# A change to a kernel

A Trainium2 kernel in Tile. Each change is traced through the code before it is run; then its result is given, and at the end why.

## The kernel

This version passes the check below. Parts that the changes do not touch are left out, as marked.

~~~python
from contextlib import ExitStack
from functools import partial
import concourse.bass as bass
import concourse.tile as tile
from concourse import mybir
from concourse.masks import make_identity
from concourse._compat import with_exitstack
FP = mybir.dt.float32
FR = mybir.dt.float32r
BF = mybir.dt.bfloat16
HF = mybir.dt.float16
U32 = mybir.dt.uint32
# ... lines 13 to 17 left out
PSUM = bass.MemoryType.PSUM
DRAM = bass.MemoryType.DRAM
P = 128
LN_EPS = 1e-5
NORM_EPS = 1e-12
MASK_SCALE = 1e16
# ... lines 24 to 27 left out
DENSE = 6
LEAD = 3
HEAD = 3
WHOLE = (6, 6, 6, 6, 6, 6, 4, 4, 4, 4, 4, 4, 3, 3, 3, 4, 4, 4, 3, 3, 3, 0)
CHUNKS = (0, 10, 9, 8, 7, 7, 7, 7, 7, 6, 6, 6, 6, 6, 6, 5, 5, 5, 5, 5, 5, 2)
# ... lines 33 to 52 left out
):
    nc = tc.nc
    N, D = x.shape
    H, _, DK = wk_d.shape
    NT = (N + P - 1) // P
    NFULL = N // P
    TAIL = N - NFULL * P
# ... lines 60 to 62 left out
    UNIT = 4
    assert N % UNIT == 0
    assert all(CHUNKS[m] + NCD <= max(CHUNKS) + 1 for m in range(DENSE, NFULL))
    NCH = 8 * ((max(CHUNKS) + 7) // 8)
    NCA = max(CHUNKS)
    NCL = max(CHUNKS[LEAD:])
    def rows(t):
        return min(P, N - t * P)
    def dense_of(m):
        return WHOLE[m]
    def alone(m):
        return DENSE <= m < NFULL
    const = ctx.enter_context(tc.tile_pool(name="const", bufs=1))
    dram = ctx.enter_context(tc.tile_pool(name="dram", bufs=1, space=DRAM))
    ident = const.tile([P, P], FP, name="ident")
    make_identity(nc, ident)
    ones = const.tile([P, P], FP, name="ones")
    nc.gpsimd.memset(ones, 1.0)
    eps = const.tile([P, 1], FP, name="eps")
    nc.gpsimd.memset(eps, LN_EPS)
    x1 = [dram.tile([P, D], FP, name=f"x1_{t}") for t in range(NT)]
    x2 = [dram.tile([P, D], FP, name=f"x2_{t}") for t in range(NT)]
    hid = dram.tile([N + 1, D], FP, name="hid")
    hidr = dram.tile([N + 1 - HEAD * P, D], FP, name="hidr")
    y = dram.tile([N, D], FP, name="y")
    h0d = dram.tile([N + 1, D], FP, name="h0d")
    g1d = dram.tile([N + 1, D], FP, name="g1d")
    g2d = dram.tile([N + 1, D], FP, name="g2d")
    listed = [dram.tile([P, max(CHUNKS[m], 1), rows(m)], FP, name=f"lst_{m}") for m in range(NT)]
    nonzero = [
        dram.tile([P, dense_of(m) + CHUNKS[m], rows(m)], U8, name=f"nz_{m}") for m in range(NT)
    ]
    GROUP, QUAD = 3, P // 4
    NGROUP = (NT + GROUP - 1) // GROUP
    WIDE, LOW = (N - HEAD * P) // 4, DENSE * P // 2
    assert N % 4 == 0 and BLK < WIDE < BLK + P and LOW + P <= BLK
    def layout(g):
        first = (dense_of(g * GROUP) if g < NT // GROUP else DENSE) * P
# ... lines 101 to 110 stand in the diff
    idx_g = const.tile([P, NT - 1, NCH], U32, name="idx_g")
    def index_g(m):
        return idx_g[:, m - 1, :]
    rdeg = const.tile([P, NT], FP, name="rdeg")
    diag_c, self_w = (const.tile([P, NT], FP, name=name) for name in ("diag_c", "self_w"))
    nc.gpsimd.memset(diag_c, 0.0)
    ones_b = const.tile([P, 1], BF, name="ones_b")
    nc.gpsimd.memset(ones_b, 1.0)
    adj_units = bass.AP(adj_t.tensor, 0, [[UNIT, N * N // UNIT], [1, UNIT]])
# ... lines 120 to 128 left out
    def load_w(pool, src, name, first=None):
        w = pool.tile([P, NCD, D], FP, name=name)
        if first:
            first(w)
        nc.sync.dma_start(out=w, in_=src.rearrange("(c p) k -> p c k", p=P))
        return w
    def norm(pool, xt, n, dst, func=AF.Identity, keep=None):
# ... lines 136 to 140 left out
        nc.scalar.activation(rstd[:n], mv[:n, 1:2], AF.Sqrt, bias=eps[:n])
        nc.vector.reciprocal(rstd[:n], rstd[:n])
        shift = keep[1] if keep else pool.tile([P, 1], FP, name="shift")
        nc.vector.tensor_scalar(
            shift[:n], mv[:n, 0:1], rstd[:n], -1.0, op0=ALU.mult, op1=ALU.mult
        )
        nc.scalar.activation(dst[:n], xt[:n], func, scale=rstd[:n], bias=shift[:n])
    def transpose_relu(psum, hn, n, dst):
        pt = psum.tile([P, NCD, P], FP, name="pt")
        for c in range(NCD):
            nc.tensor.transpose(pt[:, c, :n], hn[:n, c * P : (c + 1) * P], ident[:n, :n])
        nc.scalar.activation(dst, pt[:, :, :n], AF.Relu)
    def split_b(hi, lo, s, v, scale=1.0):
        nc.scalar.activation(hi, v, AF.Copy, scale=UP * scale)
        if scale == 1.0:
            nc.vector.tensor_tensor(lo, v, hi.bitcast(FP), ALU.subtract)
        else:
            nc.vector.scalar_tensor_tensor(
                lo, v, scale, hi.bitcast(FP), op0=ALU.mult, op1=ALU.subtract
            )
        nc.vector.scalar_tensor_tensor(
            s, lo.bitcast(FP), SHIFT, hi.bitcast(FP), op0=ALU.mult, op1=ALU.add
        )
        nc.scalar.activation(lo, lo.bitcast(FP), AF.Copy, scale=-SHIFT)
    def split_w(pool, raw, tag, first=None):
        w = [pool.tile([P, NCD, D], FR, name=f"{tag}{i}") for i in range(3)]
        for c in range(NCD):
            if first:
                first(w[0][:, c, :])
# ... lines 170 to 173 left out
    with tc.tile_pool(name="l0_slab", bufs=2) as slabs, tc.tile_pool(
        name="l0_h", bufs=1
    ) as hp, tc.tile_pool(name="l0_w", bufs=2) as wp, tc.tile_pool(
        name="l0_acc", bufs=2, space=PSUM
    ) as ps_acc, tc.tile_pool(name="l0_small", bufs=1, space=PSUM) as ps_small, tc.tile_pool(
        name="l0_list", bufs=3, space=PSUM
    ) as ps_list, tc.tile_pool(name="l0_tr", bufs=1, space=PSUM) as ps_tr, tc.tile_pool(
        name="l0_y", bufs=1, space=PSUM
    ) as ps_y:
        zero = wp.tile([1, D], FP, name="xt", bufs=3)
        nc.gpsimd.memset(zero, 0.0)
        for gd in (h0d, g1d, g2d, hid):
# ... lines 186 to 191 stand in the diff
            nc.gpsimd.memset(counts[:, i, i : i + 1], 1.0)
        ahead_of = hp.tile([P, P], FP, name="ahead_of")
        nc.vector.memset(ahead_of, 0.0)
        for d in range(QUAD, P, QUAD):
            nc.vector.tensor_add(ahead_of[:, d:], ahead_of[:, d:], ident[:, : P - d])
        off_diag = hp.tile([P, P], BF, name="off_diag")
        nc.vector.tensor_scalar(off_diag, ident, -1.0, 1.0, op0=ALU.mult, op1=ALU.add)
        kept = hp.tile([P, 2, NT], FP, name="kept")
        diag = hp.tile([P, NT], FP, name="diag")
        nc.vector.memset(diag, 0.0)
        place_i = hp.tile([P, NCH], I32, name="place_i")
        nc.gpsimd.iota(place_i, pattern=[[P, NCH]], base=1, channel_multiplier=1)
        places = hp.tile([P, NCH], FP, name="places")
        nc.vector.tensor_copy(places, place_i)
        pending, pending_c = [], []
        def in_slab():
            return slabs.tile([P, N], FP, name="ar", bufs=3).bitcast(HF)
        def count(masks):
            ms = list(masks)
            r, g = len(ms), NGROUP if ms[0] == 0 else ms[0] // GROUP
            first, wide, low = layout(g)
            lows, wides = (ps_list.tile([P, BLK], FP, name="list") for _ in range(2))
            def fill(bank, at, b, c0, w):
                for i, m in enumerate(ms):
                    n = rows(m)
                    nc.tensor.matmul(
                        bank[b * QUAD : (b + 1) * QUAD, at : at + w],
                        counts[:n, m % GROUP, :],
# ... lines 220 to 223 left out
            near_w = min(wide, BLK)
            for b in range(4):
                fill(wides, 0, b, first + b * wide, near_w)
                if wide > BLK:
                    fill(lows, LOW, b, first + b * wide + BLK, wide - BLK)
            for b in range(2):
                fill(lows, 0, b, b * low, low)
            t = hp.tile([P, WIDE], BF, name="counts4")[:, :wide]
            nc.scalar.copy(t[:, :near_w], wides[:, :near_w])
            if wide > BLK:
                nc.scalar.copy(t[:, BLK:], lows[:, LOW : LOW + wide - BLK])
            tl = hp.tile([P, LOW], BF, name="counts2")[: 2 * QUAD, :low]
            nc.scalar.copy(tl, lows[: 2 * QUAD, :low])
            for dst, src in ((cnt_l[g, : 2 * QUAD, :low], tl), (cnt_b[g, :, :wide], t)):
# ... lines 238 to 241 left out
        def degrees():
            total = in_slab()[: (NGROUP + 1) * GROUP, :N].bitcast(BF)
            for g in range(NGROUP + 1):
                load_counts(g, GROUP, total[g * GROUP : (g + 1) * GROUP])
            deg = ps_list.tile([P, NT], FP, name="list")
            for t in range(NT):
                n = rows(t)
                nc.tensor.matmul(
                    deg[:n, t : t + 1],
                    total[:, t * P : t * P + n],
                    ones_b[: (NGROUP + 1) * GROUP],
# ... lines 253 to 255 left out
            has = wp.tile([P, NT], FP, name="has", bufs=1)
            nc.vector.tensor_scalar(has, diag, 0.0, None, op0=ALU.not_equal)
            nc.vector.tensor_tensor(rdeg[:, :NFULL], deg[:, :NFULL], has[:, :NFULL], ALU.add)
            nc.vector.reciprocal(rdeg[:, :NFULL], rdeg[:, :NFULL])
            if TAIL:
                nc.vector.reciprocal(rdeg[:TAIL, NFULL:], deg[:TAIL, NFULL:])
            nc.vector.scalar_tensor_tensor(
                self_w[:, :NFULL],
                diag_c[:, :NFULL],
                0.0,
                rdeg[:, :NFULL],
                op0=ALU.not_equal,
                op1=ALU.mult,
            )
            nc.vector.tensor_scalar_mul(diag_c, diag_c, EPS12)
        def load_counts(g, r, dst):
            behind_w, wide, low = layout(g)
            for num, w, first, src in ((2, low, 0, cnt_l), (4, wide, behind_w, cnt_b)):
                nc.sync.dma_start(
                    out=dst[:, first : first + num * w].rearrange("i (b w) -> i b w", b=num),
                    in_=src[g, : num * QUAD, :w].rearrange("(b i) w -> i b w", b=num)[:r],
# ... lines 277 to 283 stand in the diff
            )
            ahead = ps_list.tile([P, BLK], FP, name="list")
# ... lines 286 to 292 stand in the diff
            r = m % GROUP + 1
            first = dense_of(m) * P
            total = both[QUAD : QUAD + r, :N].bitcast(BF)
            rank = both[:r, :N]
            load_counts(m // GROUP, r, total)
            nc.vector.tensor_scalar_min(rank[:, first:], total[:, first:], 1.0)
# ... lines 299 to 337 stand in the diff
                c = slice(c0, c0 + 8)
                at = wp.tile([P, 8], U32, name="found")
                nc.vector.max_index(at, want[:, c], ranks)
                nc.vector.tensor_scalar(
                    index_g(m)[:, c],
                    at,
                    float(N - first),
                    float(first),
# ... lines 346 to 370 stand in the diff
            for t in ts:
                h0[t] = hp.tile([P, D], FP, name=f"h{t}")
                nc.sync.dma_start(out=h0[t][: rows(t)], in_=x[span(t)])
        def norm_h0(ts):
            for t in ts:
                n = rows(t)
                keep = [kept[:, i, t : t + 1] for i in range(2)]
                norm(wp, h0[t], n, h0[t], AF.Relu, keep)
# ... lines 379 to 387 left out
        def value_weights():
            wvo = hp.tile([P, NCD, D], FP, name="wvo")
            wvt = wset.tile([P, NCD, D], FP, name="wa2")
            for r in range(NCD):
                pt = ps_tr.tile([P, NCD, P], FP, name="pt")
                for c in range(NCD):
                    for k in range(0, P, DK):
                        head = wv[:, (r * P + k) // DK, c, :]
                        nc.tensor.matmul(
                            pt[k : k + DK, c, :], head, ident, start=True, stop=True
# ... lines 398 to 414 left out
        def score_bound(last):
            sq = hp.tile([P, 2], FP, name="sq")
            for i, wqk in enumerate(scores):
                behind(sq[:1, i : i + 1], last)
                nc.scalar.activation(wqk, wqk, AF.Square, accum_out=sq[:, i : i + 1])
            tot = ps_small.tile([P, P], FP, name="rb")
            nc.tensor.matmul(tot[:, :2], ones, sq, start=True, stop=True)
            nc.scalar.copy(sq, tot[:, :2])
            nc.vector.tensor_mul(sq[:, 0:1], sq[:, 0:1], sq[:, 1:2])
            limit = (SCORE_MAX * float(DK) ** 0.5 / D) ** 2
            over = bad[:1, BAD_BOUND : BAD_BOUND + 1]
            nc.vector.tensor_scalar(over, sq[:1, 0:1], limit, None, op0=ALU.is_lt)
            nc.vector.tensor_scalar(over, over, -1.0, 1.0, op0=ALU.mult, op1=ALU.add)
        FIRST = list(range(LEAD, LEAD + GROUP))
        ZERO = list(range(LEAD))
        LATE = FIRST + ZERO
        masks, row, slab = {}, {}, {}
        def load_slab(m):
            n = rows(m)
            if m in slab:
# ... lines 435 to 469 stand in the diff
                picked = wp.tile([P, P], FP, name="dg")
                d = diag[:, m : m + 1]
                nc.vector.scalar_tensor_tensor(
                    picked, ar[:, cols], 1.0, ident, op0=ALU.mult, op1=ALU.mult, accum_out=d
                )
                others = ps_list.tile([P, BLK], FP, name="list")
                nc.tensor.matmul(others[:, :1], sgn[:, cols], ones_b, start=True, stop=True)
                nc.vector.scalar_tensor_tensor(
                    diag_c[:, m : m + 1], others[:, :1], 0.0, d, op0=ALU.is_equal, op1=ALU.mult
                )
            masks[m], row[m] = sgn, (rn, deg, cnt)
        def row_sum(m):
            n = rows(m)
            ar = slab[m]
            rn, deg, cnt = row[m]
            rsum = wp.tile([P, 1], FP, name="rsum")
            nc.scalar.activation(ar[:n], ar[:n], AF.Copy, accum_out=rsum[:n])
            nc.vector.scalar_tensor_tensor(
                deg[:n], cnt[:n], rn[:n], rsum[:n], op0=ALU.mult, op1=ALU.add
            )
            nc.vector.reciprocal(deg[:n], deg[:n])
        def attended(m):
            n = rows(m)
# ... lines 493 to 509 stand in the diff
            for c0 in range(0, num, NCL):
                k = min(NCL, num - c0)
                ac = slabs.tile([P, NCL, P], FP, name="ac", bufs=3)
                for c in range(k):
                    nc.gpsimd.indirect_dma_start(
# ... lines 515 to 520 stand in the diff
                    )
                if m < LEAD:
                    nc.gpsimd.dma_start(out=listed[m][:, c0 : c0 + k], in_=ac[:, :k, :n])
            gathers[m] = ac[:, :k, :n]
        def gather_rows(m):
            gs = []
            for c in range(CHUNKS[m]):
                g = hp.tile([P, D], FP, name=f"h{DENSE + gather_slot[0] % NGG}")
# ... lines 529 to 541 left out
        tiles_r = list(range(DENSE, NFULL))
        in_order = [list(range(t, min(t + PIECE0, NFULL))) for t in range(0, NFULL, PIECE0)]
        dense_last = [tiles_r[i : i + PIECE0] for i in range(0, len(tiles_r), PIECE0)]
        if TAIL:
            in_order.append([NFULL])
            dense_last.append([NFULL])
# ... lines 548 to 551 left out
            at = slabs.tile([P, PIECE0, P], FP, name="at", bufs=3)
            nc.sync.dma_start(
                out=at[:k, : len(ts), :n],
                in_=adj_t[
                    ts[0] * P : ts[0] * P + k * len(ts), m * P : m * P + n
                ].rearrange("(t p) m -> p t m", p=k),
            )
            return at, k
# ... lines 560 to 569 stand in the diff
                    a,
                    0.0,
                    rb[:k, :n].unsqueeze(1).to_broadcast([k, num, n]),
                    op0=ALU.is_gt,
                    op1=ALU.mult,
                )
                nc.vector.tensor_tensor(inc, inc, a, ALU.add)
            pairs = []
            if m >= LEAD:
                ts = tiles_d[: dense_of(m)]
# ... lines 580 to 582 left out
            for ts in pieces:
                at, k = blocks.pop(m) if m in blocks else load_block(m, ts)
                d = (slice(0, k), slice(0, len(ts)), slice(0, n))
                inc = slabs.tile([P, PIECE0, P], FP, name="inc", bufs=3)
                add_head(inc[d], at[d], k, len(ts))
                pairs += [(inc[:k, i, :n], h0[t][:k]) for i, t in enumerate(ts)]
            if alone(m):
                c = diag_c[:, m : m + 1]
                by = wp.tile([P, 3], FP, name="by")
# ... lines 592 to 598 stand in the diff
                ac, gs = gathers.pop(m)
                pending.append(lambda: nc.sync.dma_start(out=listed[m], in_=ac))
                inc = slabs.tile([P, NCL, P], FP, name="incl")[:, : CHUNKS[m], :n]
                add_head(inc, ac, P, CHUNKS[m])
                nc.vector.tensor_tensor(
                    ac[:1, 0, :1], ac[:1, 0, :1], inc[:1, 0, :1], ALU.min
                )
                pairs += [(inc[:, c, :], g) for c, g in enumerate(gs)]
            return pairs
        order_n = ZERO[:1] + FIRST + ZERO[1:] + list(range(LEAD + GROUP, NT))
        normed, near, far = [0], [LEAD], [LEAD]
        listable = set()
        todo = []
        def do_next(num=1):
            for job in todo[:num]:
# ... lines 614 to 618 left out
            del todo[:num]
            if todo and todo[0].func is search and todo[0].args[0] not in ranks_of:
                load_ranks(todo[0].args[0])
        def stats_to(m):
            while normed[0] <= order_n.index(m):
# ... lines 624 to 630 left out
                if t == 0 or t % GROUP == GROUP - 1 or t >= NT - 2:
                    last_block = count(masks)
                    if t not in ZERO:
                        if dense_of(t):
# ... lines 635 to 641 left out
                if t in LATE:
                    slab.pop(t)
# ... lines 644 to 646 left out
        def gathers_to(m):
# ... lines 648 to 650 left out
            while far[0] <= min(m, near[0] - 1):
                gather_rows(far[0])
                far[0] += 1
        def after(m, hn):
# ... lines 655 to 659 left out
            hT = hTs.pop(m)
# ... lines 661 to 702 left out
        for m in range(NT):
# ... lines 704 to 706 left out
            if m + 2 < NT and m + 2 >= LEAD and dense_of(m + 2):
                blocks[m + 2] = load_block(m + 2, tiles_d[: min(dense_of(m + 2), PIECE0)])
# ... lines 709 to 712 left out
            pairs = incs.pop(m)
# ... lines 714 to 724 left out
            if m:
                after(m - 1, hns.pop(m - 1))
            xt = xs.pop(m)
            nc.vector.scalar_tensor_tensor(
                xt[:n], acc[:n], row.pop(m)[1][:n], xt[:n], op0=ALU.mult, op1=ALU.add
# ... lines 730 to 738 left out
            if 0 <= step < len(LATE):
                load_slab(LATE[step])
            if 0 < step <= len(LATE):
                count_signs(LATE[step - 1], xt[:1, :1])
                attended(LATE[step - 1])
# ... lines 744 to 751 left out
                for t in range(1, LEAD):
                    gather_adj(t)
            if m == NT // 2 + 3:
                wr = load_w(wset, w1_d, "wr", lambda w: behind(w[:1, 0, :1], xt[:1, :1]))
            if m == NT // 2 + 5:
                w1 = split_w(
                    wset, wr, "wa", lambda w: behind(w[:1, :1], xt[:1, :1])
# ... lines 759 to 769 stand in the diff
    wp = short.enter_context(tc.tile_pool(name="wp", bufs=2))
    ps_a = short.enter_context(tc.tile_pool(name="ps_a", bufs=2, space=PSUM))
    ps_t = short.enter_context(tc.tile_pool(name="ps_t", bufs=2, space=PSUM))
    ps_p = short.enter_context(tc.tile_pool(name="ps_p", bufs=1, space=PSUM))
    NGG = 8
    NSLOT = NT - 2
    order_m = list(range(NFULL))
    if TAIL:
        order_m.insert(NFULL // 2, NFULL)
    order_2 = order_m[:1] + order_m[HEAD:] + order_m[1:HEAD]
    x3_last = dram.tile([P, D], FP, name="x3_last")
# ... lines 781 to 786 left out
    def sum_banks(dst, main, mixed, n):
        nc.scalar.activation(dst[:n], main[:n], AF.Copy, scale=1.0 - EPS12)
        nc.vector.scalar_tensor_tensor(
            dst[:n], mixed[:n], EPS12, dst[:n], op0=ALU.mult, op1=ALU.add
# ... lines 791 to 798 left out
    def relu_parts(v, n):
        pt = ps_t.tile([P, NCD, P], FP, name="pt")
        for c in range(NCD):
            turn(
                nc.tensor.transpose(pt[:, c, :n], v[:n, c * P : (c + 1) * P], ident[:n, :n])
            )
        hi, lo, s = (
            wp.tile([P, NCD, P], FR, name=f"v_{part}") for part in ("hi", "lo", "s")
        )
        d = (slice(None), slice(None), slice(0, n))
        nc.scalar.activation(hi[d], pt[d], AF.Relu, scale=UP)
        nc.vector.scalar_tensor_tensor(
            lo[d], pt[d], 0.0, hi[d].bitcast(FP), op0=ALU.max, op1=ALU.subtract
        )
        nc.vector.scalar_tensor_tensor(
            s[d], lo[d].bitcast(FP), SHIFT, hi[d].bitcast(FP), op0=ALU.mult, op1=ALU.add
        )
        return hi, lo, s
    def project3(parts, n, w, pool=None, names=("main", "mixed")):
# ... lines 818 to 820 left out
        for acc, a, b, first, last in (
# ... lines 822 to 824 left out
        ):
            for c in range(NCD):
                turn(
                    nc.tensor.matmul(
# ... lines 829 to 831 left out
                        start=first and c == 0,
# ... lines 833 to 838 left out
    others = [list(range(t, min(t + PIECE, NFULL))) for t in range(DENSE, NFULL, PIECE)]
    if TAIL:
        others.append([NFULL])
# ... lines 842 to 851 left out
    def load_listed(m):
        both = ap.tile([P, NCA + 1, P], FP, name="ac")
        ac = both[:, : CHUNKS[m], : rows(m)]
        nc.sync.dma_start(out=ac, in_=listed[m])
        return ac, both[:, -NCD:, :].rearrange("p c k -> p (c k)")
    def gather(m, gd, gs=None):
        gs = gs or [gathered() for _ in range(CHUNKS[m])]
        for c in range(CHUNKS[m]):
# ... lines 860 to 868 left out
    def aggregate(m, parts, shifted, gd, marked, bias):
        n = rows(m)
        whole, num = dense_of(m), CHUNKS[m]
        if marked:
            nz = ap.tile([P, NMARK, P], U8, name="nz", bufs=3)
            def mark(i, a):
                k, ts = a.shape[:2]
                nc.scalar.activation(nz[:k, i : i + ts, :n], a, AF.Sign)
        main = ps_a.tile([P, D], FP, name="agg") if dense_of(m) else None
        mixed = ps_a.tile([P, D], FP, name="aggs")
        chunks = []
        if num:
            ac, spare = load_listed(m)
            if alone(m):
                nc.sync.dma_start(out=spare, in_=gd[span(m)])
                nc.vector.scalar_tensor_tensor(
                    spare, spare, diag_c[:, m : m + 1], bias, op0=ALU.mult, op1=ALU.add
                )
                bias = spare
# ... lines 888 to 890 left out
        for ts in ([t for t in ts if t < whole] for ts in dense):
# ... lines 892 to 902 left out
            nc.vector.tensor_tensor(lo[d], raw, hi[d].bitcast(FP), ALU.subtract)
            nc.vector.scalar_tensor_tensor(
                s[d], lo[d].bitcast(FP), SHIFT, hi[d].bitcast(FP), op0=ALU.mult, op1=ALU.add
            )
            for i, t in enumerate(ts):
                ghi, glo, gs_ = gs[i]
                first, last = t == 0, t == whole - 1
                for acc, a, b, st, sp in (
                    (main, hi, ghi, first, False),
                    (main, lo, glo, False, last),
                    (mixed, s, gs_, first, False),
                ):
                    turn(nc.tensor.matmul(acc[:n], a[:k, i, :n], b[:k], start=st, stop=sp))
        if chunks:
            for c, (a, g) in enumerate(chunks):
                turn(
                    nc.tensor.matmul(
# ... lines 920 to 922 left out
                        start=(c == 0 and not dense_of(m)),
# ... lines 924 to 936 left out
        if marked:
            nc.sync.dma_start(out=nonzero[m], in_=nz[:, : whole + num, :n])
        return main, mixed, bias
    def aggregated(m, parts, shifted, gd, bias, marked=False):
        n = rows(m)
        u = wp.tile([P, D], FP, name="u")
        main, mixed, bias = aggregate(m, parts, shifted, gd, marked, bias)
        if dense_of(m):
            nc.scalar.activation(u[:n], main[:n], AF.Copy, scale=1.0 - EPS12)
            nc.vector.tensor_add(u[:n], u[:n], bias[:n])
            nc.vector.scalar_tensor_tensor(
                u[:n], mixed[:n], EPS12, u[:n], op0=ALU.mult, op1=ALU.add
            )
        else:
            nc.vector.scalar_tensor_tensor(
                u[:n], mixed[:n], EPS12, bias[:n], op0=ALU.mult, op1=ALU.add
# ... lines 953 to 956 left out
    def load_bias(src, name):
        row = wsetb.tile([P, D], FP, name=name)
        nc.sync.dma_start(out=row, in_=src.unsqueeze(0).to_broadcast([P, D]))
        return row
# ... lines 961 to 964 left out
    def fetch(t):
# ... lines 966 to 969 left out
        nc.gpsimd.indirect_dma_start(
# ... lines 971 to 973 left out
            in_offset=bass.IndirectOffsetOnAxis(ap=idx[:n, t : t + 1], axis=0),
        )
    def first_product(t):
# ... lines 977 to 986 left out
        main, mixed = project3(relu_parts(hn, n), n, w1, *banks)
# ... lines 988 to 1009 left out
    for i, m in enumerate(order_m):
        in_turn[0] = i > 0
        if i:
            last = order_m[i - 1]
            near = relu_parts(sums.pop(last), rows(last))
# ... lines 1015 to 1020 left out
    g2_rows(m, relu_parts(sums.pop(m), rows(m)))
# ... lines 1022 to 1036 left out
    def split_h(hi, ht, n):
        nc.scalar.copy(hi[:n], ht[:n])
        lo = ht[:n].bitcast(FR)
        nc.vector.tensor_tensor(lo, ht[:n], hi[:n].bitcast(FP), ALU.subtract)
# ... lines 1041 to 1069 left out
        return wp.tile([P, NCD, P], FR, name=name).rearrange("p c k -> p (c k)")
    FULL = (0, 1, 2, 3)
    listed_h, marks, banks = {}, {}, {}
    def gather_h(m):
        whole, num = dense_of(m), CHUNKS[m]
        nz = marks[m] = ap.tile([P, NMARK, P], U8, name="nz", bufs=3)
        nc.sync.dma_start(out=nz[:, : whole + num, : rows(m)], in_=nonzero[m])
        listed_h[m] = gather(
            m, hidr if whole else hid, [next(places_h) for _ in range(num)]
# ... lines 1079 to 1090 left out
    def products_of(m):
        return 2 * (dense_of(m) + CHUNKS[m])
    def whole_h(m, pieces=dense):
        n = rows(m)
        for ts in ([t for t in ts if t < dense_of(m)] for ts in pieces):
# ... lines 1096 to 1104 left out
    def listed_products(m):
        n = rows(m)
        whole, num = dense_of(m), CHUNKS[m]
        mask = ap.tile([P, NCA + 1, P], FR, name="ac")[:, :num, :n]
        nc.scalar.copy(mask, marks[m][:, whole : whole + num, :n])
        for c, g in enumerate(listed_h.pop(m)):
# ... lines 1111 to 1115 left out
    def finish_h(m):
        n = rows(m)
        if m == NFULL:
            xo = wp.tile([P, D], FP, name="go")
            nc.sync.dma_start(out=xo[:n], in_=x3_last[:n])
        else:
            xo = x3.pop(m)
        nc.vector.scalar_tensor_tensor(
            xo[:n], banks.pop(m)[:n], rdeg[:n, m : m + 1], xo[:n], op0=ALU.mult, op1=ALU.add
# ... lines 1125 to 1134 left out
    def full_steps():
# ... lines 1136 to 1141 left out
        for ts in dense + others:
# ... lines 1143 to 1151 left out
            for j, m in enumerate(FULL):
# ... lines 1153 to 1155 left out
                nc.vector.tensor_scalar(mask, raw, 0.0, None, op0=ALU.not_equal)
# ... lines 1157 to 1163 left out
    order_3 = [m for m in range(NT) if m not in FULL and m != NFULL]
    order_3.insert(NT // 2, NFULL)
    FIRST = 2
    EARLY, FINAL = [list(range(HEAD, DENSE)), list(range(HEAD - 1))], [[HEAD - 1]]
    assert order_2[-1] == HEAD - 1
    zs = {}
    def x3_rows(m, parts):
# ... lines 1171 to 1177 left out
        if m == NFULL:
            xt = wp.tile([P, D], FP, name="go")
        else:
            place = {order_2[-1]: "gs0", NSLOT: f"slot{order_2[-1]}"}.get(m, f"slot{m}")
# ... lines 1182 to 1184 left out
        if m == NFULL:
            nc.sync.dma_start(out=x3_last[:n], in_=xt[:n])
        norm(wp, xt, n, z)
        zs[m] = z
    def hid_rows(m, parts):
        n = rows(m)
        main, mixed = project3(parts, n, w)
        go = wp.tile([P, D], FP, name="go")
        sum_banks(go, main, mixed, n)
        nc.vector.tensor_add(go[:n], go[:n], bl[:n])
        nc.sync.dma_start(out=hid[span(m)], in_=go[:n])
        if m >= HEAD:
            r0 = (m - HEAD) * P
            nc.sync.dma_start(out=hidr[r0 : r0 + n], in_=go[:n])
        elif m == order_2[-1]:
            hi, lo = (gp.tile([P, D], FR, name=f"g{part}{m}") for part in ("hi", "lo"))
            nc.scalar.copy(hi, go)
            nc.vector.tensor_tensor(lo, go, hi.bitcast(FP), ALU.subtract)
            halves[m] = hi, lo
        if alone(m):
# ... lines 1205 to 1214 stand in the diff
            if m == 0:
                w = split_w(wsetb, wr, "wb")
            if dense_of(m) and m not in FULL:
                nc.vector.tensor_scalar_add(
                    index_g(m)[:, : CHUNKS[m]], index_g(m)[:, : CHUNKS[m]], float(-HEAD * P)
                )
# ... lines 1221 to 1232 stand in the diff
    for k in order_3[:AHEAD]:
        if k not in marks:
            gather_h(k)
        whole_h(k, EARLY)
    for i, m in enumerate(order_3):
        listed_products(m)
        if i < AHEAD:
# ... lines 1240 to 1249 left out
        if i == 1:
            some = wp.tile([P, 1], FP, name="some", bufs=1)
            nc.vector.tensor_reduce(some, bad, AX.X, ALU.add)
            tot = ps_t.tile([P, 1], FP, name="pt")
            nc.tensor.matmul(tot, ones, some, start=True, stop=True)
# ... lines 1255 to 1260 left out
    x3 = [dram.tile([P, D], FP, name=f"x3_{t}") for t in range(NT)]
    with tc.If(general > 0):
        with tc.tile_pool(name="l0_g", bufs=2) as gp, tc.tile_pool(
            name="l0_gh", bufs=1
        ) as hp, tc.tile_pool(name="l0_gps", bufs=2, space=PSUM) as ps:
            hs = []
            for t in range(NT):
# ... lines 1268 to 1270 left out
                h = hp.tile([P, D], FP, name=f"h{t}")
                norm(gp, xt, n, h, AF.Relu)
                hs.append(h)
            for m in range(NT):
                n = rows(m)
                cols = slice(m * P, m * P + n)
                ar = gp.tile([P, N], FP, name="ar")
                nc.sync.dma_start(out=ar[:n], in_=adj[cols])
                pos = gp.tile([P, N], FP, name="pos", bufs=1)
                nc.vector.tensor_scalar(pos[:n], ar[:n], 0.0, None, op0=ALU.is_gt)
                rsum, cnt, rn = (
                    gp.tile([P, 1], FP, name=name) for name in ("rsum", "cnt", "rn")
                )
                nc.vector.tensor_reduce(cnt[:n], pos[:n], AX.X, ALU.add)
                nc.vector.tensor_reduce(rsum[:n], ar[:n], AX.X, ALU.add)
                nc.scalar.activation(rn[:n], cnt[:n], AF.Sqrt)
                nc.vector.tensor_scalar_max(rn[:n], rn[:n], NORM_EPS)
                nc.vector.reciprocal(rn[:n], rn[:n])
                dg = gp.tile([P, P], FP, name="dg")
                nc.vector.tensor_scalar(dg[:n, :n], ident[:n, :n], rn[:n], None, op0=ALU.mult)
                rb = ps.tile([P, P], FP, name="rb")
                nc.tensor.matmul(rb[:, :n], ones[:n], dg[:n, :n], start=True, stop=True)
                nc.vector.scalar_tensor_tensor(
                    cnt[:n], cnt[:n], rn[:n], rsum[:n], op0=ALU.mult, op1=ALU.add
                )
                nc.vector.reciprocal(cnt[:n], cnt[:n])
                acc = ps.tile([P, D], FP, name="acc")
                for t in range(NT):
# ... lines 1299 to 1302 left out
                    nc.vector.scalar_tensor_tensor(
                        inc[:k, :n], at[:k, :n], 0.0, rb[:k, :n], op0=ALU.is_gt, op1=ALU.mult
# ... lines 1305 to 1311 left out
                nc.vector.scalar_tensor_tensor(
                    xt[:n], acc[:n], cnt[:n], xt[:n], op0=ALU.mult, op1=ALU.add
                )
                nc.sync.dma_start(out=x1[m][:n], in_=xt[:n])
        with tc.tile_pool(name="l1_qkv", bufs=1) as qkvp:
# ... lines 1317 to 1320 left out
            qk_scale = float(DK) ** -0.5
            with tc.tile_pool(name="l1_pw", bufs=1) as pwp, tc.tile_pool(
                name="l1_ph", bufs=2
            ) as php, tc.tile_pool(name="l1_px", bufs=3) as pxp, tc.tile_pool(
                name="l1_pps", bufs=2, space=PSUM
            ) as ps_tr, tc.tile_pool(name="l1_pacc", bufs=4, space=PSUM) as ps_acc:
# ... lines 1327 to 1368 left out
            with tc.tile_pool(name="l1_bias", bufs=2) as bp, tc.tile_pool(
                name="l1_p", bufs=2
            ) as pp, tc.tile_pool(name="l1_pT", bufs=3) as ptp, tc.tile_pool(
                name="l1_x", bufs=1
            ) as xp, tc.tile_pool(name="l1_st", bufs=4) as stp, tc.tile_pool(
                name="l1_s", bufs=2, space=PSUM
            ) as ps_s, tc.tile_pool(name="l1_t", bufs=2, space=PSUM) as ps_t, tc.tile_pool(
                name="l1_o", bufs=1, space=PSUM
            ) as ps_o, tc.tile_pool(name="l1_y", bufs=1, space=PSUM) as ps_y:
                SW = 2 * BLK
                for m in range(NT):
                    n = rows(m)
                    cols = slice(m * P, m * P + n)
                    bias = bp.tile([P, N], FP, name="bias")
                    nc.sync.dma_start(out=bias[:n], in_=adj[cols])
                    nc.vector.tensor_max(bias[:n, cols], bias[:n, cols], ident[:n, :n])
                    nc.vector.tensor_scalar(
                        bias[:n], bias[:n], 1.0, MASK_SCALE, op0=ALU.subtract, op1=ALU.mult
# ... lines 1387 to 1389 left out
                    for h in range(H):
                        oc, r0 = divmod(h * DK, P)
                        p = pp.tile([P, N], FP, name="p")
                        for s0 in range(0, N, SW):
# ... lines 1394 to 1404 left out
                            nc.vector.tensor_add(
                                p[:n, s0 : s0 + sw], s[:n, :sw], bias[:n, s0 : s0 + sw]
# ... lines 1407 to 1410 left out
                        nc.scalar.activation(
                            p[:n], p[:n], AF.Exp, bias=nmax[:n], accum_out=sums[:n, h : h + 1]
                        )
                        for t0 in range(0, NT, 4):
# ... lines 1415 to 1417 left out
                            for t in ts:
                                k = rows(t)
                                nc.tensor.transpose(
                                    pt[:k, t - t0, :n], p[:n, t * P : t * P + k], ident[:n, :n]
# ... lines 1422 to 1426 left out
                            if len(full) < len(ts):
                                copy(pT[:TAIL, len(full), :n], pt[:TAIL, len(full), :n])
# ... lines 1429 to 1440 left out
                    nc.vector.tensor_tensor(
                        o[:n].rearrange("p (h k) -> p h k", k=DK),
                        acc_o[:n].rearrange("p (h k) -> p h k", k=DK),
                        rs[:n].unsqueeze(2).to_broadcast([n, H, DK]),
                        ALU.mult,
                    )
                    po = ps_y.tile([P, NCD, P], FP, name="y")
                    for c in range(NCD):
                        nc.tensor.transpose(
                            po[:, c, :n], o[:n, c * P : (c + 1) * P], ident[:n, :n]
# ... lines 1451 to 1458 left out
        with ExitStack() as gen:
            atp = gen.enter_context(tc.tile_pool(name="at", bufs=2))
            wp = gen.enter_context(tc.tile_pool(name="wp", bufs=3))
            hp = gen.enter_context(tc.tile_pool(name="hp", bufs=2))
# ... lines 1463 to 1466 left out
            gp = l2.enter_context(tc.tile_pool(name="g", bufs=2))
# ... lines 1468 to 1476 left out
            nc.sync.dma_start(out=bf, in_=bf_d.unsqueeze(0).to_broadcast([P, D]))
            nc.sync.dma_start(out=bl, in_=b_d.unsqueeze(0).to_broadcast([P, D]))
# ... lines 1479 to 1481 left out
            groups = [list(range(t, min(t + GRP, NFULL))) for t in range(0, NFULL, GRP)]
            if TAIL:
                groups.append([NFULL])
            def adj_blocks(c0, nb):
                for g in groups:
                    a = atp.tile([P, GRP, BLK], FP, name="a")
                    if rows(g[0]) < P:
                        nc.sync.dma_start(
                            out=a[:TAIL, 0, :nb], in_=adj_t[NFULL * P : N, c0 : c0 + nb]
# ... lines 1491 to 1502 left out
            def norm_project(xt, n, wmat, dst, bias=None):
                hn = wp.tile([P, D], FP, name="hn")
                norm(wp, xt, n, hn)
                hT = hp.tile([P, NCD, P], FP, name="hTt")
# ... lines 1507 to 1509 left out
                if bias is None:
                    nc.vector.tensor_copy(dst, acc[:n])
                else:
                    nc.vector.tensor_add(dst, acc[:n], bias[:n])
            def aggregate_relu(g, bias, c0, nb, block, count):
                accs = [ps_a.tile([P, BLK], FP, name=f"agg{c}") for c in range(NCD)]
                for t, k, a in adj_blocks(c0, nb):
                    if count:
                        nz = wp.tile([P, BLK], FP, name="nz", bufs=2)
                        nc.vector.tensor_scalar(
# ... lines 1520 to 1523 left out
                            op0=ALU.not_equal,
                            op1=ALU.add,
                            accum_out=degp[:k, t, block : block + 1],
# ... lines 1527 to 1535 left out
                hT = hp.tile([P, NCD, BLK], FP, name="hT")
                for c in range(NCD):
                    nc.scalar.activation(
                        hT[:, c, :nb], accs[c][:, :nb], AF.Relu, bias=bias[:, c : c + 1]
# ... lines 1540 to 1589 left out
            for t in range(NT):
# ... lines 1591 to 1594 left out
                nc.vector.tensor_tensor(
                    lo[:n, t, :], ht[:n], hi[:n, t, :].bitcast(FP), ALU.subtract
# ... lines 1597 to 1600 left out
            for block in range(NB):
# ... lines 1602 to 1609 left out
                for t, k, a in adj_blocks(c0, nb):
                    nz = wp.tile([P, BLK], FR, name="mask", bufs=2)
                    nc.vector.tensor_scalar(nz[:k, :nb], a[:k, :nb], 0.0, None, op0=ALU.not_equal)
# ... lines 1613 to 1622 left out
                for m in nodes:
                    n = rows(m)
                    xo = wp.tile([P, D], FP, name="xo", bufs=4)
                    nc.vector.scalar_tensor_tensor(
                        xo[:n], accs[m][:n], rdeg[:n, m : m + 1], xs[m][:n], op0=ALU.mult, op1=ALU.add
# ... lines 1628 to 1656 left out
~~~

## The check

Each version is built for the chip and then run in the instruction-level simulator with its race detector on. The run must end, and the outputs must be finite and agree with the reference within bounds. A version can fail by a data race, a semaphore race, a deadlock, NaN or inf, wrong values, a read of memory that it has not written, or a refusal by the build. The simulator fills memory that was never written with NaN and refuses most reads of bytes that still belong to an earlier tile. Tile gives a tile its slot at its first write; tiles of one tag take their slots in the order in which the code first writes them, while other ready work may be reordered; a deadlock over slots is found when the kernel is built. The race detector takes semaphore waits and drains, with what follows from them, as order. Queue order serves between TensorE's matmuls and transposes, except in the row-tile case below; on another engine it does not order a compute instruction's write after an earlier compute instruction's read, whatever the distance. It also counts as data races, when nothing orders them, two engines on one PSUM bank and 32-partition quadrant, reads included; two matmuls from different row tiles of one tiling mode into one bank and quadrant; and two Pool instructions in which different Q7 cores both read or both write the same 16 partitions, the cores being counted from each operand's start partition. A wait on an engine's compute instruction covers its earlier compute instructions. Most reads of SBUF or PSUM bytes last written under another tensor's name are refused, padding included.

## Change 1, to the kernel above

~~~diff
--- before.py
+++ after.py
@@ -101,10 +101,10 @@
         return first, (N - first) // 4, first // 2
     cnt_b = dram.tile([NGROUP + 1, P, WIDE], BF, name="cnt_b")
     cnt_l = dram.tile([NGROUP + 1, P, LOW], BF, name="cnt_l")
-    rank_b = dram.tile([NGROUP, P, WIDE], HF, name="rank_b")
-    rank_l = dram.tile([1, N], HF, name="rank_l")
+    rank_b = dram.tile([NGROUP, GROUP, 4 * WIDE + 1], HF, name="rank_b")
+    rank_l = dram.tile([1, N + 1], HF, name="rank_l")
     idx = const.tile([P, NT], U32, name="idx")
-    BAD_BOUND, BAD_NEG, BAD_MANY = NT, NT + 1, 2 * NT + 1
+    BAD_NEG, BAD_MANY, BAD_BOUND = NT, 2 * NT, 3 * NT
     bad = const.tile([P, 3 * NT + 1], FP, name="bad")
     nc.gpsimd.memset(bad, 0.0)
     flag = const.tile([P, 1], I32, name="flag")
@@ -186,6 +186,30 @@
             nc.gpsimd.dma_start(out=gd[N:], in_=zero)
         nc.gpsimd.dma_start(out=hidr[N - HEAD * P :], in_=zero)
         idx_a = hp.tile([P, NT, NCH], U32, name="idx_a")
+        tops = hp.tile([P, NT, 8], FP, name="tops")
+        at_top = hp.tile([P, NT, 8], U32, name="at_top")
+        cnts, sums_sgn, ends, caps = (
+            hp.tile([P, NT], FP, name=name) for name in ("cnts", "sums_sgn", "ends", "caps")
+        )
+        tiny = hp.tile([P, 1], FP, name="tiny")
+        for t, v in ((cnts, 0.0), (sums_sgn, 0.0), (ends, 0.0), (tiny, NORM_EPS * NORM_EPS)):
+            nc.gpsimd.memset(t, v)
+        for t in range(NT):
+            nc.gpsimd.memset(caps[:, t : t + 1], float(CHUNKS[t] * P + 1))
+        if TAIL:
+            nc.gpsimd.memset(tops[:, NFULL, :], 0.0)
+            nc.gpsimd.memset(tops[:, NFULL, 0:1], 2.0)
+            nc.gpsimd.memset(at_top[:, NFULL, :], 0)
+        def flags():
+            score = wp.tile([P, NT, 2], FP, name="score", bufs=1)
+            nc.vector.tensor_scalar(
+                score, tops[:, :, 0:2], 1.0, MASK_SCALE, op0=ALU.subtract, op1=ALU.mult
+            )
+            nc.vector.tensor_tensor(bad[:, :NT], score[:, :, 1], score[:, :, 0], ALU.is_ge)
+            nc.vector.tensor_tensor(
+                bad[:, BAD_NEG : BAD_NEG + NT], sums_sgn, cnts, ALU.not_equal
+            )
+            nc.vector.tensor_tensor(bad[:, BAD_MANY : BAD_MANY + NT], ends, caps, ALU.is_gt)
         counts = hp.tile([P, GROUP, QUAD], BF, name="counts")
         nc.gpsimd.memset(counts, 0.0)
         for i in range(GROUP):
@@ -277,7 +301,8 @@
                 )
         def rank_blocks(ms, last_block):
             wide = layout(ms[0] // GROUP)[1]
-            rk = hp.tile([P, WIDE], HF, name="rk")[:, :wide]
+            row_end = hp.tile([P, WIDE + 1], HF, name="rk")
+            rk, end = row_end[:, :wide], row_end[:, wide : wide + 1]
             sums, offs = (wp.tile([P, 1], FP, name=name) for name in ("sums", "offs"))
             nc.vector.tensor_scalar(
                 rk, last_block, 1.0, None, op0=ALU.min, op1=ALU.add, accum_out=sums
@@ -286,7 +311,13 @@
             nc.tensor.matmul(ahead[:, :1], ahead_of, sums, start=True, stop=True)
             nc.scalar.copy(offs, ahead[:, :1])
             nc.vector.tensor_tensor_scan(rk, rk, rk, offs[:, 0:1], ALU.add, ALU.max)
-            nc.sync.dma_start(out=rank_b[ms[0] // GROUP, :, :wide], in_=rk)
+            nc.vector.tensor_scalar_add(end, row_end[:, wide - 1 : wide], 1.0)
+            for b in range(4):
+                w = wide + b // 3
+                nc.sync.dma_start(
+                    out=rank_b[ms[0] // GROUP, : len(ms), b * wide : b * wide + w],
+                    in_=row_end[b * QUAD : b * QUAD + len(ms), :w],
+                )
         def rank_rows(ms):
             both = in_slab()
             m = ms[-1]
@@ -299,39 +330,30 @@
             nc.vector.tensor_tensor_scan(
                 rank[:, first:], rank[:, first:], rank[:, first:], 0.0, ALU.add, ALU.max
             )
-            if first:
-                nc.sync.dma_start(
-                    out=rank_b[m // GROUP, :, : (N - first) // 4].rearrange(
-                        "(b i) w -> i b w", b=4
-                    )[:r],
-                    in_=rank[:, first:].rearrange("i (b w) -> i b w", b=4),
-                )
-            else:
-                nc.sync.dma_start(out=rank_l, in_=rank)
+            nc.vector.tensor_scalar_add(both[:r, N : N + 1], rank[:, N - 1 : N], 1.0)
+            nc.sync.dma_start(
+                out=rank_b[m // GROUP, :r, : N - first + 1] if first else rank_l,
+                in_=both[:r, first : N + 1],
+            )
         ranks_of = {}
         def load_ranks(m):
             first = dense_of(m) * P
             num = N - first
             if first:
                 ranks = slabs.tile([P, N + 1 - HEAD * P], HF, name="ranks", bufs=2)
-                ranks = ranks[:, : num + 1]
-                q, wide = m % GROUP, num // 4
-                row = rank_b[m // GROUP, :, :wide].rearrange("(b i) w -> i b w", b=4)[q : q + 1]
-                nc.sync.dma_start(
-                    out=ranks[:, :num].rearrange("p (b w) -> p b w", b=4),
-                    in_=row.to_broadcast([P, 4, wide]),
-                )
+                q = m % GROUP
+                row = rank_b[m // GROUP, q : q + 1, : num + 1]
             else:
-                ranks = in_slab()[:, : N + 1]
-                nc.sync.dma_start(out=ranks[:, :N], in_=rank_l.to_broadcast([P, N]))
+                ranks, row = in_slab(), rank_l
+            ranks = ranks[:, : num + 1]
+            nc.sync.dma_start(out=ranks, in_=row.to_broadcast([P, num + 1]))
             ranks_of[m] = ranks
         def search(m):
             first = dense_of(m) * P
             num = N - first
             ranks = ranks_of.pop(m)
-            end = wp.tile([P, 1], FP, name="end")
-            nc.vector.tensor_scalar_add(end, ranks[:, num - 1 : num], 1.0)
-            nc.vector.tensor_copy(ranks[:, num : num + 1], end)
+            end = ends[:, m : m + 1]
+            nc.vector.tensor_copy(end, ranks[:, num : num + 1])
             want = wp.tile([P, NCH], FP, name="want")
             nc.vector.tensor_scalar(want, places, end, None, op0=ALU.min)
             for c0 in range(0, CHUNKS[m], 8):
@@ -346,25 +368,14 @@
                     op0=ALU.min,
                     op1=ALU.add,
                 )
-                node = wp.tile([P, 8], FP, name="node")
                 nc.vector.tensor_scalar(
-                    node,
+                    idx_a[:, m, c],
                     at,
                     float(N - 1 - first),
                     float(N // UNIT),
                     op0=ALU.min,
                     op1=ALU.mult,
                 )
-                nc.vector.tensor_scalar_add(
-                    idx_a[:, m, c], node, float((first * N + m * P) // UNIT)
-                )
-            nc.vector.tensor_scalar(
-                bad[:, BAD_MANY + m : BAD_MANY + m + 1],
-                end,
-                float(CHUNKS[m] * P + 1),
-                None,
-                op0=ALU.is_gt,
-            )
         NGG = NT - DENSE
         h0 = {}
         def load_h0(ts):
@@ -435,35 +446,26 @@
                 return
             slab[m] = slabs.tile([P, N], FP, name="ar", bufs=3)
             nc.sync.dma_start(out=slab[m][:n], in_=adj[m * P : m * P + n])
-        def flag_negative(m, sum_sgn, cnt):
-            n = rows(m)
-            nc.vector.tensor_tensor(
-                bad[:n, BAD_NEG + m : BAD_NEG + m + 1], sum_sgn[:n], cnt[:n], ALU.not_equal
-            )
         def count_signs(m, last):
             sgn = slabs.tile([P, N], BF, name="sgn", bufs=GROUP)
-            cnt, sum_sgn = (wp.tile([P, 1], FP, name=name, bufs=4) for name in ("cnt", "sum_sgn"))
             behind(sgn[:1, :1], last)
-            nc.scalar.activation(sgn, slab[m], AF.Sign, accum_out=sum_sgn)
-            nc.scalar.activation(sgn, sgn, AF.Relu, accum_out=cnt)
-            flag_negative(m, sum_sgn, cnt)
+            nc.scalar.activation(sgn, slab[m], AF.Sign, accum_out=sums_sgn[:, m : m + 1])
+            nc.scalar.activation(sgn, sgn, AF.Relu, accum_out=cnts[:, m : m + 1])
         def row_norm(m):
             n = rows(m)
             ar = slab[m]
-            cnt, sum_sgn = (wp.tile([P, 1], FP, name=name, bufs=4) for name in ("cnt", "sum_sgn"))
+            cnt, sum_sgn = cnts[:, m : m + 1], sums_sgn[:, m : m + 1]
+            if m in LATE:
+                cnt = sum_sgn = wp.tile([P, 1], FP, name="sum_sgn", bufs=4)
             rn, deg = (wp.tile([P, 1], FP, name=name, bufs=10) for name in ("rn", "deg"))
             sgn = slabs.tile([P, N], BF, name="sgn", bufs=GROUP)
             nc.scalar.activation(sgn[:n], ar[:n], AF.Sign, accum_out=sum_sgn[:n])
             if m in LATE:
-                cnt = sum_sgn
                 nc.vector.tensor_scalar_max(cnt[:n], cnt[:n], 0.0)
             else:
                 nc.scalar.activation(sgn[:n], sgn[:n], AF.Relu, accum_out=cnt[:n])
-            nc.scalar.activation(rn[:n], cnt[:n], AF.Sqrt)
-            nc.vector.tensor_scalar_max(rn[:n], rn[:n], NORM_EPS)
+            nc.scalar.activation(rn[:n], cnt[:n], AF.Sqrt, bias=tiny[:n])
             nc.vector.reciprocal(rn[:n], rn[:n])
-            if m not in LATE:
-                flag_negative(m, sum_sgn, cnt)
             if alone(m):
                 cols = slice(m * P, (m + 1) * P)
                 nc.vector.tensor_tensor(sgn[:, cols], sgn[:, cols], off_diag, ALU.mult)
@@ -493,17 +495,8 @@
             cols = slice(m * P, m * P + n)
             ar = slab.pop(m)
             nc.vector.tensor_max(ar[:n, cols], ar[:n, cols], ident[:n, :n])
-            top = wp.tile([P, 8], FP, name="top")
-            nc.vector.max(top[:n], ar[:n])
-            at_top = wp.tile([P, 8], U32, name="at_top")
-            nc.vector.max_index(at_top[:n], top[:n], ar[:n])
-            nc.vector.tensor_copy(idx[:n, m : m + 1], at_top[:n, 0:1])
-            nc.vector.tensor_scalar(
-                top[:n, 0:2], top[:n, 0:2], 1.0, MASK_SCALE, op0=ALU.subtract, op1=ALU.mult
-            )
-            nc.vector.tensor_tensor(
-                bad[:n, m : m + 1], top[:n, 1:2], top[:n, 0:1], ALU.is_ge
-            )
+            nc.vector.max(tops[:n, m, :], ar[:n])
+            nc.vector.max_index(at_top[:n, m, :], tops[:n, m, :], ar[:n])
         gathers, gather_slot = {}, [0]
         def gather_adj(m):
             n, num = rows(m), CHUNKS[m]
@@ -515,6 +508,7 @@
                         out=ac[:, c, :n],
                         out_offset=None,
                         in_=adj_units,
+                        element_offset=dense_of(m) * P * N + m * P,
                         in_offset=bass.IndirectOffsetOnAxis(
                             ap=idx_a[:, m, c0 + c : c0 + c + 1], axis=0
                         ),
@@ -560,10 +554,10 @@
         def incidence(m):
             n = rows(m)
             rn = row[m][0]
-            dg = wp.tile([P, P], FP, name="dg")
-            nc.vector.tensor_scalar(dg[:n, :n], ident[:n, :n], rn[:n], None, op0=ALU.mult)
             rb = ps_small.tile([P, P], FP, name="rb")
-            nc.tensor.matmul(rb[:, :n], ones[:n], dg[:n, :n], start=True, stop=True)
+            nc.tensor.matmul(
+                rb[:, :n], rn[:n].to_broadcast([n, P]), ident[:n, :n], start=True, stop=True
+            )
             def add_head(inc, a, k, num):
                 nc.vector.scalar_tensor_tensor(
                     inc,
@@ -592,7 +586,7 @@
                 nc.scalar.activation(by[:, 2:3], c, AF.Sign)
                 nc.scalar.activation(by[:, 2:3], by[:, 2:3], AF.Identity, scale=rn, bias=c)
                 nc.scalar.activation(by[:, :2], kept[:, :, m], AF.Copy, scale=by[:, 2:3])
-                own = wp.tile([P, D], FP, name="own")
+                own = wp.tile([P, D], FP, name="own", bufs=1)
                 nc.scalar.activation(own, xs[m], AF.Relu, scale=by[:, 0:1], bias=by[:, 1:2])
                 pairs.append((ident, own))
             if m >= LEAD:
@@ -759,11 +753,13 @@
                 )
                 wr = load_w(wset, w3_d, "wr")
         flush()
+        nc.vector.tensor_copy(idx, at_top[:, :, 0])
         degrees()
         after(NT - 2, None)
         after(NT - 1, hns.pop(NT - 1))
         after(NT - 1, None)
         flush()
+        flags()
     gp = short.enter_context(tc.tile_pool(name="g", bufs=1))
     wsetb = short.enter_context(tc.tile_pool(name="wsetb", bufs=1))
     ap = short.enter_context(tc.tile_pool(name="ap", bufs=2))
@@ -1205,10 +1201,12 @@
             nc.vector.scalar_tensor_tensor(
                 x3[m], go, self_w[:, m : m + 1], x3[m], op0=ALU.mult, op1=ALU.add
             )
-    for i in range(NT + 2):
+    for i in range(NT + 3):
         if 1 <= i <= NT:
             last = order_2[i - 1]
             near = relu_parts(sums.pop(last), rows(last))
+        if i >= 3:
+            far = relu_parts(zs.pop(order_2[i - 3]), rows(order_2[i - 3]))
         if i < NT:
             m = order_2[i]
             sums[m] = aggregated(m, second_parts, second_product, g2d, bias3)
@@ -1221,12 +1219,10 @@
         elif i == NT:
             for k in order_3[:FIRST]:
                 gather_h(k)
-        if i >= 2:
-            far = relu_parts(zs.pop(order_2[i - 2]), rows(order_2[i - 2]))
         if 1 <= i <= NT:
             x3_rows(last, near)
-        if i >= 2:
-            hid_rows(order_2[i - 2], far)
+        if i >= 3:
+            hid_rows(order_2[i - 3], far)
     in_turn[0] = False
     steps = full_steps()
     AHEAD = 3
~~~

### Trace

1. The diff, hunk by hunk.
- `rank_b` becomes `[NGROUP, GROUP, 4*WIDE+1]`, `rank_l` becomes `[1, N+1]`, and the `bad` columns are renumbered.
- New `hp` tiles `tops`, `at_top`, `cnts`, `sums_sgn`, `ends`, `caps`, `tiny`, with Pool memsets; new `flags()`.
- `rank_blocks`: tile `rk` gains a column `end`; four DMAs into `rank_b`.
- `rank_rows`, `load_ranks`: the end value travels with the row.
- `search`: `end` lives in `ends`; `idx_a` is written in one op; the `bad` write goes.
- `count_signs`, `row_norm`: accumulate into `cnts`, `sums_sgn`; `Sqrt` with `bias=tiny`.
- `attended`: writes `tops`, `at_top`.
- `gather_adj`: `element_offset`.
- `incidence`: `dg` goes, `rn` is broadcast as stationary operand; `own` gets `bufs=1`.
- Loop end: `idx` copy and `flags()`.
- Second-layer loop: `far` and `hid_rows` lag 3 instead of 2, with `far` moved up.

2. Sizes. `WHOLE` has 22 entries, so NT = 22, NFULL = 21, NGROUP = 8. N is not printed. With N = 2688 + TAIL, WIDE = (N − 384)/4 lies between 576 and 608, which fits `BLK < WIDE < BLK + P` for BLK = 512. `bad` has 67 columns: 0–21 scores, 22–43 negatives, 44–65 many, 66 bound. The four ranges are disjoint.

3. `rank_blocks`. Does the new layout rebuild the row? Partition `b*QUAD + i` holds block b of row i. For b = 0, 1, 2, `w = wide`; for b = 3, `w = wide + 1`, so columns run to `4*wide + 1` ≤ `4*WIDE + 1`. With `first` a multiple of 128 and `N % 4 == 0`, `4*wide = num`. Column `num` then holds the `end` of partition 96 + i, the last rank plus one, which equals the old `ranks[num-1] + 1`. `end` is written on all 128 partitions by `tensor_scalar_add(end, ...)` before the DMA of block 3, and Tile orders the two through the shared tile. Ranks at or under the cap 10·128 + 1 = 1281 are exact in fp16.

4. Are all rows that `load_ranks` reads written? It reads row `q = m % GROUP` of group `m // GROUP`, and the store writes rows `: len(ms)`. Group 6 (tiles 18–20) has `layout` first = 3·128, matching `dense_of`. `count` fires for `t >= NT - 2`, so t = 20 closes group 6. Tile 21 has `dense_of` 0 and uses `rank_l`. The contents of `ms` at the call sit in left-out lines; `count` places row m at `m % GROUP`, which agrees with `len(ms)` rows for groups that start at a multiple of 3.

5. `rank_rows`. `both` is an fp32 `[P, N]` slab seen as 2N fp16 columns, so column N exists. `both[:r, N:N+1]` is written before the DMA reads `both[:r, first:N+1]`. `total` sits on partitions 32 and up, apart from it. For m = 21, r = 1, matching `rank_l`'s single row. For m = 1, 2, first = 768 and group 0 receives `:r` rows of width N − 767. In `load_ranks` the slice `[:, :num+1]` fits `N + 1 - HEAD*P` since first ≥ 384.

6. `search` and `gather_adj`. Old index: `min(at, N-1-first)·(N/4) + (first·N + m·P)/4` in units of 4 elements. New: the first term as index, plus `first·N + m·P` elements. The sum is identical if `element_offset` counts elements of `adj_units`, as its name says. The Trainium skill does not say how this argument is lowered. The largest index is below 2816·704, under 2^24, so the U32 result is exact. Is `dense_of(m)*P` the same `first`? Both come from `dense_of(m) * P`.

7. First reads of the new tiles. `ends[:, 0]` is never searched (`CHUNKS[0] = 0`); the memset leaves 0 against cap 1, no flag. `cnts` and `sums_sgn` are memset whole, so the tail tile's partitions past TAIL compare 0 with 0. For `LATE` tiles `count_signs` fills the columns, while `row_norm` uses its own `sum_sgn` tile, as the old `cnt = sum_sgn` did. `tops[:, 21]` is memset to (2, 0, …): score0 = 1e16, score1 = −1e16, `is_ge` false. Columns 0–20 need `attended(m)` for every tile; the old `idx[:n, m]` needed the same, and the `LATE` calls are printed while the others are left out. `idx` copies `at_top[:, :, 0]`, with the tail column preset to 0. Is `idx` read before the copy? The printed reader is `fetch`, defined after the pool block; `after`'s body is left out.

8. Pool neighbours. The memsets of `tops[:, NFULL, :]` and `tops[:, NFULL, 0:1]` write the same bytes, both from partition 0 over 128 partitions. The same Q7 core writes each 16 partitions, so the core-crossing rule is not met, and Tile records the write-after-write. The `caps` memsets touch disjoint columns from partition 0.

9. `Sqrt` bias. `sqrt(cnt + 1e-24)`: for cnt ≥ 1 the fp32 sum is cnt; for cnt = 0 it is 1e-12, the old clamp, and 1e-24 is a normal fp32. `rn` stays finite at 1e12. In `LATE`, `tensor_scalar_max(cnt, cnt, 0.0)` keeps the argument positive.

10. `incidence`. `lhsT[k, p] = rn[k]`, rhs the identity, so `rb[p, j] = rn[j]`, the old value. Output is 128 × n fp32 in one bank with `start=True`. Dim 0 of the broadcast steps partitions, and the Trainium skill page "SBUF — State Buffer" says later dims are element steps in the partition; a step of 0 stays inside the tile. Whether the build accepts a zero-step stationary operand is not stated. `rn` now lives until the matmul, where before it lived until `dg`, the same call, so the 10 slots are not stretched.

11. `own` with one slot. It is written in `incidence(m)` and released by the matmuls of tile m. Lookahead: `own` of m+1 waits for tile m's matmuls. Those need `incs[m]`, `xs[m]`, gathers and an `acc` slot, none printed as depending on `own` of m+1. The distance between `incidence` and `incs.pop(m)` is left out. A lookahead of one or two only stalls, because first writes follow code order and tile m's reads come earlier than tile m+1's.

12. Lag 3. At trip i, `near` (tile i−1) takes `v_hi/v_lo/v_s`, then `far` (tile i−3); two live of `bufs=2`, both released by `x3_rows` and `hid_rows` in the same trip. `zs`: trip 1 writes z0, trip 2 z1, trip 3 reads z0 and then `x3_rows` writes z2. Two z are live at any write, the same as before, where `far` also preceded `x3_rows`: correction, the old loop held one (z0 read at trip 2 before z1). Two now fit if `z` has `wp`'s 2 slots; its allocation is left out. Both `near` and `far` now span `aggregated`; `aggregate` line 892–902 allocates `hi, lo, s` unseen, but `near` already spanned it. Last trips: i = 24 handles `order_2[21]`, so all 22 `hid` rows are written. `gather_h` at i = 22 reads `hidr` for `order_3[:2]` = 4, 5. `order_2` ends with tiles 20, 1, 2 after the order 0, 3, …; `order_2[19]` = 20. At i = 22, `hid_rows(order_2[19])` runs after the `elif i == NT` branch, so `gather_h` is traced before tile 20's rows reach `hidr`. In the old loop `order_2[19]` was written at i = 21, before the gather.

13. Following it. Tile 20 ≥ HEAD writes `hidr[2176:2304]`. The gathers for tiles 4 and 5 (whole = 6) index nonzero columns from 768 up, with 7 chunks each, so some fall in nodes 2560–2687. Traced before the write, the gathers precede it and read unwritten DRAM, which holds NaN.

14. Weighing. Steps 3–11 close, with the zero-step operand and `element_offset` as possible build risks. Step 13 holds on every schedule: the early `gather_h` reads `hidr` rows not yet written. The forecast is a read of unwritten memory, with NaN as the alternative report.

Verdict before the run: it reads memory that it has not written, or goes out of bounds (chance of passing: 6 in 100).

### Result

The version produced NaN or inf.

~~~text
NonfiniteError: hidr_114 has 22016 nan elements, 33.59375% of the runs that the gather moves
~~~

## Trying a fix

Steps 12 and 13 found it. In the message, 22016 is 43 rows of 512, and 43 of one gather's 128 rows are 33.59375%; `hidr` lacks tile 20's rows because `elif i == NT` kept its trip while `hid_rows` moved one trip later.

~~~diff
--- before.py
+++ after.py
@@ -1217,5 +1217,5 @@
                     index_g(m)[:, : CHUNKS[m]], index_g(m)[:, : CHUNKS[m]], float(-HEAD * P)
                 )
-        elif i == NT:
+        elif i == NT + 1:
             for k in order_3[:FIRST]:
                 gather_h(k)
~~~

Trip 22 writes tile 20's rows, and trip 23 gathers for tiles 4 and 5 before `hid_rows` of tile 1, as before the change. The added pad row and all `hidr` rows are then written. The gathers now follow `x3_rows` of tile 2, which could matter if `places_h` shared its slot; the old order makes that unlikely. A race elsewhere, in left-out users of `z` or `idx`, could have been hidden by the NaN. Chance of passing: 85 in 100.

The patched version passed the check.

The run confirms that the branch's trip was the fault for the build and simulator; the patched version was not run on a chip. The patch cures it: the reads now stand after the last `hidr` write. The gathers are now traced after `x3_rows` of tile 2, not before it. Placing the loop over `gather_h` after `hid_rows` in trip 22 would also put the reads after that write (not run). What the forecast says of `places_h` was a guess at left-out lines.

## Why change 1 failed

The rule comes from the code: `gather_h` for `order_3[:FIRST]`, tiles 4 and 5, must be traced after `hid_rows` of every tile whose `hidr` rows it can read. The lists of tiles 4 and 5 start at column 768, so these are tiles 6 to 21. Before the change the lag of 2 protected `elif i == NT:`, since the last such tile was written at trip 21. Tiles 1 and 2, which come later in `order_2`, never enter `hidr`.

A chip would be harmed too: by the same code order it would gather stale HBM rows for listed neighbours (not run).

The trace in hindsight. The message reports NaN, which step 14 named only as the alternative to a refused read. The refusal covers bytes of an earlier tile, while never-written `hidr` rows are filled with NaN. Steps 12 and 13 decided the case: `order_2[19]` = 20, trip 22 and rows 2176–2303 all recount. Step 12's "the same as before" was false, two live `z` against one, and was corrected in place. Step 10 misplaced the last read of `rn`: for `alone(m)` tiles the activation with `scale=rn` reads it after `dg` in the old code and after the matmul in the new; its conclusion on the 10 slots stands.

Steps 4, 7, 11 and 12 rested on left-out lines, and step 13's "some fall in nodes 2560–2687" rested on the data. The patched version settles `element_offset`, the broadcast `rn` operand, `own` with `bufs=1` and the `z` slots for the build and simulator only.

To carry over. When the lag of a pipelined loop stage changes, recompute where each DRAM write is traced, by trip and by place within the trip. Then check that every branch fixed to a trip number, such as `i == NT`, comes after the last write whose bytes it reads.
